# A change to a kernel

A Trainium2 kernel in Tile for eight cores. Each change is traced through the code before it is run; then its result is given, and at the end why.

## The inputs

From the reference program:

~~~python
kernel_name = 'mk_xattn_seq_d1_seqx_r4_088bf2'
~~~

The reference program's inputs, by name, type and shape, before any split over the cores:

~~~text
x: bfloat16 [8, 112, 320]
ctx_2048: bfloat16 [8, 375, 512]
fside_S_0: bfloat16 [112]
L0_xattn_W_q: bfloat16 [320, 320]
L0_xattn_W_k: bfloat16 [512, 320]
L0_xattn_W_v: bfloat16 [512, 320]
L0_xattn_W_k_ip: bfloat16 [512, 320]
L0_xattn_W_v_ip: bfloat16 [512, 320]
L0_xattn_W_out: bfloat16 [320, 320]
L0_xattn_b_out: bfloat16 [320]
~~~

## The kernel

This version passes the check below.

~~~python
import numpy as np
import ml_dtypes
from concourse import mybir
BF = mybir.dt.bfloat16
F32 = mybir.dt.float32
ACT = mybir.ActivationFunctionType
ALU = mybir.AluOpType
AX = mybir.AxisListType
B, S, C, T, E = 8, 112, 320, 375, 512
H, DH, NT = 20, 16, 4
TX = T - NT
CCH = [(0, 128), (128, 128), (256, 64)]
TCH = [(0, 128), (128, 128), (256, 115)]
TROW = [128, 128, 119]
CORES = ("core_a", "core_b", "hbm")
def input_shard_spec():
    return {"x": (CORES, None, None), "ctx_2048": (CORES, None, None)}
def _consts():
    m = np.zeros((128, 128 + 2 + 8 + 20), np.float32)
    m[:, :128] = np.eye(128)
    p = np.arange(128)
    m[:, 128] = 0.25 * ((p // 16) % 2 == 0)
    m[:, 129] = 0.25 * ((p // 16) % 2 == 1)
    m[p, 130 + p // 16] = 1.0
    return m
def kernel(tc, ins, outs):
    nc = tc.nc
    x, ctx, fs = ins["x"], ins["ctx_2048"], ins["fside_S_0"]
    wq, wk, wv = ins["L0_xattn_W_q"], ins["L0_xattn_W_k"], ins["L0_xattn_W_v"]
    wki, wvi, wo, bo = (ins["L0_xattn_W_k_ip"], ins["L0_xattn_W_v_ip"],
                        ins["L0_xattn_W_out"], ins["L0_xattn_b_out"])
    out = outs[0]
    cst_d = nc.inline_tensor(_consts().astype(ml_dtypes.bfloat16), name="cst")
    with tc.sbuf_pool(name="sb", bufs=1) as sb, tc.psum_pool(name="ps", bufs=1) as ps:
        def st(shape, dt, name):
            return sb.tile(shape, dt, name=name)
        def pt(tag, shape, dt=F32):
            return ps.tile(shape, dt, tag=tag, name=tag)
        cst = st([128, 158], BF, "cst_s")
        ident = cst[:, 0:128]
        cx = st([128, 3, E], BF, "cx")
        xs = st([S, C], BF, "xs")
        wqs = st([128, 3, C], BF, "wqs")
        wos = st([128, 3, C], BF, "wos")
        wks = st([128, 4, C], BF, "wks")
        wvs = st([128, 4, C], BF, "wvs")
        wkis = st([128, 4, C], BF, "wkis")
        wvis = st([128, 4, C], BF, "wvis")
        fss = st([S, 1], BF, "fss")
        bos = st([S, C], BF, "bos")
        for i in range(3):
            n = TROW[i]
            nc.sync.dma_start(out=cx[0:n, i, :], in_=ctx[0, i * 128:i * 128 + n, :])
        nc.scalar.dma_start(out=cst[:], in_=cst_d[:, :])
        nc.scalar.dma_start(out=xs[:], in_=x[0])
        r4 = lambda w: w[:, :].rearrange("(c p) f -> p c f", p=128)
        nc.sync.dma_start(out=wks[:], in_=r4(wk))
        nc.scalar.dma_start(out=wqs[:, 0:2, :], in_=wq[0:256, :].rearrange("(c p) f -> p c f", p=128))
        nc.scalar.dma_start(out=wqs[0:64, 2, :], in_=wq[256:320, :])
        nc.sync.dma_start(out=wvs[:], in_=r4(wv))
        nc.scalar.dma_start(out=wkis[:], in_=r4(wki))
        nc.sync.dma_start(out=wvis[:], in_=r4(wvi))
        nc.scalar.dma_start(out=wos[:, 0:2, :], in_=wo[0:256, :].rearrange("(c p) f -> p c f", p=128))
        nc.scalar.dma_start(out=wos[0:64, 2, :], in_=wo[256:320, :])
        nc.sync.dma_start(out=fss[:], in_=fs[:].unsqueeze(1))
        nc.sync.dma_start(out=bos[:], in_=bo[:].unsqueeze(0).broadcast_to([S, C]))
        textT = st([128, 4, T], BF, "textT")
        xT = st([128, 3, S], BF, "xT")
        for c in range(4):
            p = pt(f"S{c % 3}", [128, T], BF)
            for i in range(3):
                n = TROW[i]
                nc.tensor.transpose(p[:, i * 128:i * 128 + n], cx[0:n, i, c * 128:(c + 1) * 128], ident[0:n, 0:n])
            (nc.vector.tensor_copy if c % 2 else nc.scalar.copy)(textT[:, c, :], p[:])
        p = pt("A0", [128, 3, S], BF)
        for j, (o, n) in enumerate(CCH):
            nc.tensor.transpose(p[0:n, j, :], xs[:, o:o + n], ident[0:S, 0:S])
        nc.vector.tensor_copy(xT[:, 0:2, :], p[:, 0:2, :])
        nc.vector.tensor_copy(xT[0:64, 2, :], p[0:64, 2, :])
        qT = st([128, 3, S], BF, "qT")
        qB = st([128, 3, 4 * S], BF, "qB")
        kT = st([128, 3, TX], BF, "kT")
        nc.gpsimd.memset(qB[:], 0.0)
        for j, (o, n) in enumerate(CCH):
            p = pt("A1", [128, S])
            for k, (ko, kn) in enumerate(CCH):
                nc.tensor.matmul(p[0:n, :], lhsT=wqs[0:kn, k, o:o + n], rhs=xT[0:kn, k, :], start=k == 0, stop=k == 2)
            nc.scalar.copy(qT[0:n, j, :], p[0:n, :])
            for a in range(0, n, 32):
                pr = (a // 32) % 2
                for eo in range(2):
                    hs = (2 * pr + eo) * S
                    nc.vector.tensor_scalar(qB[a:a + 32, j, hs:hs + S], p[a:a + 32, :],
                                            cst[a:a + 32, 128 + eo:129 + eo], None, ALU.mult)
        for j, (o, n) in enumerate(CCH):
            p = pt(f"Y{j}", [128, TX])
            for c in range(4):
                nc.tensor.matmul(p[0:n, :], lhsT=wks[:, c, o:o + n], rhs=textT[:, c, 0:TX], start=c == 0, stop=c == 3)
            nc.scalar.copy(kT[0:n, j, :], p[0:n, :])
        G = st([128, 3, TX], BF, "G")
        VA = st([128, 3, H, DH + 1 + NT], BF, "VA")
        nc.gpsimd.memset(VA[:, :, :, DH:DH + 1], 1.0)
        n2p = pt("A0", [128, NT])
        ipsq = st([128, 4, NT], BF, "ipsq")
        ones = st([128, 128], BF, "ones")
        nc.gpsimd.memset(ones[:], 1.0)
        ipn = st([128, NT], F32, "ipn")
        nc.vector.tensor_tensor(ipsq[:], textT[:, :, TX:T], textT[:, :, TX:T], ALU.mult)
        for c in range(4):
            nc.tensor.matmul(n2p[:], lhsT=ones[:], rhs=ipsq[:, c, :], start=c == 0, stop=c == 3)
        nc.vector.tensor_scalar(ipn[:], n2p[:], 1e-24, None, ALU.max)
        cm = st([128, 80], F32, "cm")
        nc.gpsimd.memset(cm[:], -0.5)
        ipr = st([128, NT], F32, "ipr")
        nc.gpsimd.tensor_tensor(ipr[:], ipn[:], cm[:, 0:NT], ALU.pow)
        for i in range(3):
            o, n = TCH[i]
            p = pt(f"S{i}", [128, T - o])
            for c in range(4):
                nc.tensor.matmul(p[0:n, :], lhsT=textT[:, c, o:o + n], rhs=textT[:, c, o:T], start=c == 0, stop=c == 3)
            nc.vector.tensor_copy(G[0:n, i, o:o + n], p[0:n, 0:n])
            if i < 2:
                nc.scalar.mul(G[0:n, i, o + n:TX], p[0:n, n:TX - o], 2.0)
            nc.vector.scalar_tensor_tensor(
                VA[0:n, i, :, DH + 1:], p[0:n, TX - o:].unsqueeze(1).broadcast_to([n, H, NT]), 0.5,
                ipr[0:n, :].unsqueeze(1).broadcast_to([n, H, NT]), ALU.mult, ALU.mult)
        for i in range(3):
            o, n = TCH[i]
            p = pt(f"Y{i}", [128, C])
            for c in range(4):
                nc.tensor.matmul(p[0:n, :], lhsT=textT[:, c, o:o + n], rhs=wvs[:, c, :], start=c == 0, stop=c == 3)
            nc.vector.tensor_copy(VA[0:n, i, :, 0:DH], p[0:n, :].rearrange("p (h d) -> p h d", h=H))
        kB = st([128, 3, 32], BF, "kB")
        vB = st([128, 3, 80], BF, "vB")
        nc.gpsimd.memset(vB[:], 0.0)
        ipa = st([S, H, NT], F32, "ipa")
        vw = st([80, C], BF, "vw")
        for w, dst in ((wkis, 0), (wvis, 1)):
            p = pt("A0", [128, 3, NT])
            for j, (o, n) in enumerate(CCH):
                for c in range(4):
                    nc.tensor.matmul(p[0:n, j, :], lhsT=w[:, c, o:o + n], rhs=textT[:, c, TX:T], start=c == 0, stop=c == 3)
            for j, (o, n) in enumerate(CCH):
                nh = n // DH
                if dst == 0:
                    d = kB[0:n, j, 0:nh * NT]
                else:
                    d = vB[0:n, j, 32 * j:32 * j + nh * NT]
                nc.vector.tensor_tensor(
                    d.rearrange("p (h m) -> p h m", m=NT),
                    p[0:n, j, :].unsqueeze(1).broadcast_to([n, nh, NT]),
                    cst[0:n, 130:130 + nh].unsqueeze(2).broadcast_to([n, nh, NT]), ALU.mult)
        p = pt("A0", [S, 80])
        for j, (o, n) in enumerate(CCH):
            w = n // DH * NT
            nc.tensor.matmul(p[:, 32 * j:32 * j + w], lhsT=qT[0:n, j, :], rhs=kB[0:n, j, 0:w], start=True, stop=True)
        nc.vector.tensor_scalar(ipa[:].rearrange("p h m -> p (h m)"), p[:], 0.25, None, ALU.mult)
        p = pt("A1", [80, C])
        for j, (o, n) in enumerate(CCH):
            nc.tensor.matmul(p[:], lhsT=vB[0:n, j, :], rhs=wos[0:n, j, :], start=j == 0, stop=j == 2)
        nc.scalar.copy(vw[:], p[:])
        xb = st([S, C], F32, "xb")
        nc.gpsimd.tensor_tensor(xb[:], xs[:], bos[:], ALU.add)
        txt = st([S, H, DH], BF, "txt")
        pip = st([S, H, NT], BF, "pip")
        W4 = 4 * S
        def small(h0, nh, a, a0):
            def t(name, shape):
                return st(shape, F32, f"{name}{h0}")
            rD = t("rD", [S, nh, 1])
            nc.vector.reciprocal(rD[:], a[0:S, a0:a0 + nh, DH:DH + 1])
            nc.vector.tensor_tensor(txt[:, h0:h0 + nh, :], a[0:S, a0:a0 + nh, 0:DH],
                                    rD[:].broadcast_to([S, nh, DH]), ALU.mult)
            n1 = t("n1", [S, nh, 1])
            nc.vector.tensor_tensor(n1[:], a[0:S, a0:a0 + nh, 21:22], rD[:], ALU.mult)
            nc.vector.tensor_tensor(n1[:], n1[:], rD[:], ALU.mult)
            nc.vector.tensor_scalar(n1[:], n1[:], 1e-24, None, ALU.max)
            n2 = t("n2", [S, nh, 1])
            nc.gpsimd.tensor_tensor(n2[:], n1[:], cm[0:S, 0:nh].unsqueeze(2), ALU.pow)
            sm = t("sm", [S, nh, NT])
            nc.vector.tensor_tensor(n2[:], n2[:], rD[:], ALU.mult)
            nc.vector.tensor_tensor(sm[:], a[0:S, a0:a0 + nh, 17:21], n2[:].broadcast_to([S, nh, NT]), ALU.mult)
            nc.vector.tensor_tensor(sm[:], sm[:], ipa[:, h0:h0 + nh, :], ALU.add)
            mx = t("mx", [S, nh])
            nc.vector.tensor_reduce(mx[:], sm[:], AX.X, ALU.max)
            nc.vector.tensor_tensor(sm[:], sm[:], mx[:].unsqueeze(2).broadcast_to([S, nh, NT]), ALU.subtract)
            nc.scalar.activation(sm[:], sm[:], ACT.Exp)
            dn = t("dn", [S, nh])
            nc.vector.tensor_reduce(dn[:], sm[:], AX.X, ALU.add)
            nc.vector.reciprocal(dn[:], dn[:])
            nc.vector.tensor_scalar(dn[:], dn[:], fsf[:, 0:1], None, ALU.mult)
            nc.vector.tensor_tensor(pip[:, h0:h0 + nh, :], sm[:], dn[:].unsqueeze(2).broadcast_to([S, nh, NT]), ALU.mult)
        fsf = st([S, 1], F32, "fsf")
        nc.vector.tensor_copy(fsf[:], fss[:])
        eall = st([128, 5, 3, W4 + 16], BF, "eall")
        pall = st([128, 5, 3, W4 + 16], BF, "pall")
        nc.gpsimd.memset(eall[:, :, :, W4:], 0.0)
        nc.gpsimd.memset(pall[:, :, :, W4:], 0.0)
        for q in range(5):
            j, base = q // 2, 64 * (q % 2)
            es, pss = [], []
            for i in range(3):
                o, n = TCH[i]
                p = pt(f"S{i}", [128, W4])
                nc.tensor.matmul(p[0:n, :], lhsT=kT[base:base + 64, j, o:o + n], rhs=qB[base:base + 64, j, :], start=True, stop=True)
                e = eall[:, q, i, :]
                nc.scalar.activation(e[0:n, 0:W4], p[0:n, :], ACT.Exp)
                es.append(e)
            for jj in range(3):
                oj, nj = TCH[jj]
                p = pt(f"Y{jj}", [128, W4])
                for i in range(jj + 1):
                    n = TCH[i][1]
                    nc.tensor.matmul(p[0:nj, :], lhsT=G[0:n, i, oj:oj + nj], rhs=es[i][0:n, 0:W4], start=i == 0, stop=i == jj)
                pp = pall[:, q, jj, :]
                nc.vector.tensor_tensor(pp[0:nj, 0:W4], es[jj][0:nj, 0:W4], p[0:nj, :], ALU.mult)
                pss.append(pp)
            a = pt(f"A{q % 2}", [128, 4, 22])
            for h in range(4):
                for i in range(3):
                    n = TCH[i][1]
                    nc.tensor.matmul(a[:, h, 0:21], lhsT=es[i][0:n, h * S:h * S + 128], rhs=VA[0:n, i, 4 * q + h, :], start=i == 0, stop=i == 2)
            for h in range(4):
                for i in range(3):
                    n = TCH[i][1]
                    nc.tensor.matmul(a[:, h, 21:22], lhsT=pss[i][0:n, h * S:h * S + 128], rhs=ones[0:n, 0:1], start=i == 0, stop=i == 2)
            small(4 * q, 4, a, 0)
        txtT = st([128, 3, S], BF, "txtT")
        pipT = st([80, S], BF, "pipT")
        p = pt("S0", [128, 4, S], BF)
        tf = txt[:].rearrange("p h d -> p (h d)")
        for j, (o, n) in enumerate(CCH):
            nc.tensor.transpose(p[0:n, j, :], tf[:, o:o + n], ident[0:S, 0:S])
        nc.vector.tensor_copy(txtT[:, 0:2, :], p[:, 0:2, :])
        nc.vector.tensor_copy(txtT[0:64, 2, :], p[0:64, 2, :])
        p2 = pt("S1", [80, S], BF)
        nc.tensor.transpose(p2[:], pip[:].rearrange("p h m -> p (h m)"), ident[0:S, 0:S])
        nc.scalar.copy(pipT[:], p2[:])
        po = pt("S2", [S, C])
        for j, (o, n) in enumerate(CCH):
            nc.tensor.matmul(po[:], lhsT=txtT[0:n, j, :], rhs=wos[0:n, j, :], start=j == 0, stop=False)
        nc.tensor.matmul(po[:], lhsT=pipT[:], rhs=vw[:], start=False, stop=True)
        mine = st([S, C], BF, "mine")
        nc.vector.tensor_tensor(mine[:], po[:], xb[:], ALU.add)
        every = st([S, 8, C], BF, "every")
        with tc.collective(replica_groups=[list(range(8))], shared_outs=[every[:]], sems=1) as cc:
            (recv,) = cc.sems
            cc.remote_dma_broadcast_einops(every[:], mine[:], remote_sem=recv, repeat="R p f -> S p R f")
            cc.wait_inc(recv, 16, acquire=[every[:]])
        nc.sync.dma_start(out=out.rearrange("b s c -> s b c"), in_=every[:])
~~~

## The check

Each version is built for the chip and then run in the instruction-level simulator with its race detector on. The run must end, and the outputs must be finite and agree with the reference within bounds. A version can fail by a data race, a semaphore race, a deadlock, NaN or inf, wrong values, a read of memory that it has not written, or a refusal by the build. The simulator fills memory that was never written with NaN and refuses most reads of bytes that still belong to an earlier tile. Tile gives a tile its slot at its first write; tiles of one tag take their slots in the order in which the code first writes them, while other ready work may be reordered; a deadlock over slots is found when the kernel is built.

## Change 1, to the kernel above

~~~diff
--- before.py
+++ after.py
@@ -6,17 +6,24 @@
 ACT = mybir.ActivationFunctionType
 ALU = mybir.AluOpType
 AX = mybir.AxisListType
-B, S, C, T, E = 8, 112, 320, 375, 512
+ET = mybir.EngineType
+S, C, T, E = 112, 320, 375, 512
 H, DH, NT = 20, 16, 4
 TX = T - NT
-CCH = [(0, 128), (128, 128), (256, 64)]
+TP = 384
 TCH = [(0, 128), (128, 128), (256, 115)]
 TROW = [128, 128, 119]
+COFF = [0, 128, 192]
 CORES = ("core_a", "core_b", "hbm")
+BANK = 2048
+W4 = 4 * S
+QP = W4 + 16
+OP = 8 * S + 16
+LNS = float(2.0 ** 24)
 def input_shard_spec():
     return {"x": (CORES, None, None), "ctx_2048": (CORES, None, None)}
 def _consts():
-    m = np.zeros((128, 128 + 2 + 8 + 20), np.float32)
+    m = np.zeros((128, 140), np.float32)
     m[:, :128] = np.eye(128)
     p = np.arange(128)
     m[:, 128] = 0.25 * ((p // 16) % 2 == 0)
@@ -31,12 +38,15 @@
                         ins["L0_xattn_W_out"], ins["L0_xattn_b_out"])
     out = outs[0]
     cst_d = nc.inline_tensor(_consts().astype(ml_dtypes.bfloat16), name="cst")
+    V, A, P, M = nc.vector, nc.scalar, nc.gpsimd, nc.tensor
     with tc.sbuf_pool(name="sb", bufs=1) as sb, tc.psum_pool(name="ps", bufs=1) as ps:
         def st(shape, dt, name):
             return sb.tile(shape, dt, name=name)
-        def pt(tag, shape, dt=F32):
-            return ps.tile(shape, dt, tag=tag, name=tag)
-        cst = st([128, 158], BF, "cst_s")
+        cnt = [0]
+        def pt(bank, shape, dt=F32):
+            cnt[0] += 1
+            return ps.tile(shape, dt, name=f"ps{cnt[0]}", tag=f"ps{cnt[0]}", offset=bank * BANK)
+        cst = st([128, 140], BF, "cst_s")
         ident = cst[:, 0:128]
         cx = st([128, 3, E], BF, "cx")
         xs = st([S, C], BF, "xs")
@@ -48,200 +58,246 @@
         wvis = st([128, 4, C], BF, "wvis")
         fss = st([S, 1], BF, "fss")
         bos = st([S, C], BF, "bos")
+        warm = st([128, 512], BF, "warm")
+        tiny = st([128, 1], F32, "tiny")
+        textT = st([128, 4, TP], BF, "textT")
+        xT = st([128, 3, S], BF, "xT")
+        qT = st([128, 3, S], BF, "qT")
+        qB = st([128, 3, 2, S], BF, "qB")
+        kT = st([128, 3, TP], BF, "kT")
+        G = st([128, 3, TX], BF, "G")
+        VA = st([128, 3, H, DH + 1 + NT], BF, "VA")
+        ones = st([128, 128], BF, "ones")
+        eall = st([128, 3, 3, OP], BF, "eall")
+        pall = st([128, 5, 3, QP], BF, "pall")
+        kB = st([128, 3, 32], BF, "kB")
+        vB = st([128, 3, 80], BF, "vB")
+        r4 = lambda w: w[:, :].rearrange("(c p) f -> p c f", p=128)
+        nc.scalar.dma_start(out=cst[:], in_=cst_d[:, :])
         for i in range(3):
             n = TROW[i]
             nc.sync.dma_start(out=cx[0:n, i, :], in_=ctx[0, i * 128:i * 128 + n, :])
-        nc.scalar.dma_start(out=cst[:], in_=cst_d[:, :])
-        nc.scalar.dma_start(out=xs[:], in_=x[0])
-        r4 = lambda w: w[:, :].rearrange("(c p) f -> p c f", p=128)
-        nc.sync.dma_start(out=wks[:], in_=r4(wk))
-        nc.scalar.dma_start(out=wqs[:, 0:2, :], in_=wq[0:256, :].rearrange("(c p) f -> p c f", p=128))
-        nc.scalar.dma_start(out=wqs[0:64, 2, :], in_=wq[256:320, :])
+        nc.scalar.dma_start(out=wks[:], in_=r4(wk))
+        nc.sync.dma_start(out=xs[:], in_=x[0])
+        nc.sync.dma_start(out=wqs[:, 0:2, :], in_=wq[0:256, :].rearrange("(c p) f -> p c f", p=128))
+        nc.sync.dma_start(out=wqs[64:128, 2, :], in_=wq[256:320, :])
         nc.sync.dma_start(out=wvs[:], in_=r4(wv))
-        nc.scalar.dma_start(out=wkis[:], in_=r4(wki))
+        nc.sync.dma_start(out=wkis[:], in_=r4(wki))
         nc.sync.dma_start(out=wvis[:], in_=r4(wvi))
-        nc.scalar.dma_start(out=wos[:, 0:2, :], in_=wo[0:256, :].rearrange("(c p) f -> p c f", p=128))
-        nc.scalar.dma_start(out=wos[0:64, 2, :], in_=wo[256:320, :])
+        nc.sync.dma_start(out=wos[:, 0:2, :], in_=wo[0:256, :].rearrange("(c p) f -> p c f", p=128))
+        nc.sync.dma_start(out=wos[64:128, 2, :], in_=wo[256:320, :])
         nc.sync.dma_start(out=fss[:], in_=fs[:].unsqueeze(1))
         nc.sync.dma_start(out=bos[:], in_=bo[:].unsqueeze(0).broadcast_to([S, C]))
-        textT = st([128, 4, T], BF, "textT")
-        xT = st([128, 3, S], BF, "xT")
-        for c in range(4):
-            p = pt(f"S{c % 3}", [128, T], BF)
+        V.memset(warm[:], 0.0)
+        V.memset(tiny[:], 1.0)
+        P.memset(wqs[0:64, 2, :], 0.0)
+        P.memset(textT[:, :, T:TP], 0.0)
+        P.memset(ones[:], 1.0)
+        P.memset(vB[:], 0.0)
+        P.memset(VA[:, :, :, DH:DH + 1], 1.0)
+        P.memset(eall[:, :, :, 8 * S:], 0.0)
+        P.memset(pall[:, :, :, W4:], 0.0)
+        P.memset(wos[0:64, 2, :], 0.0)
+        with tc.manual_schedule(engines={ET.PE, ET.Activation, ET.DVE}):
+            A.activation(tiny[:], tiny[:], ACT.Ln)
+            A.activation(tiny[:], tiny[:], ACT.Exp)
+            wp = pt(7, [128, 512])
+            for _ in range(6):
+                M.matmul(wp[:], lhsT=warm[:, 0:128], rhs=warm[:], start=True, stop=True)
             for i in range(3):
                 n = TROW[i]
-                nc.tensor.transpose(p[:, i * 128:i * 128 + n], cx[0:n, i, c * 128:(c + 1) * 128], ident[0:n, 0:n])
-            (nc.vector.tensor_copy if c % 2 else nc.scalar.copy)(textT[:, c, :], p[:])
-        p = pt("A0", [128, 3, S], BF)
-        for j, (o, n) in enumerate(CCH):
-            nc.tensor.transpose(p[0:n, j, :], xs[:, o:o + n], ident[0:S, 0:S])
-        nc.vector.tensor_copy(xT[:, 0:2, :], p[:, 0:2, :])
-        nc.vector.tensor_copy(xT[0:64, 2, :], p[0:64, 2, :])
-        qT = st([128, 3, S], BF, "qT")
-        qB = st([128, 3, 4 * S], BF, "qB")
-        kT = st([128, 3, TX], BF, "kT")
-        nc.gpsimd.memset(qB[:], 0.0)
-        for j, (o, n) in enumerate(CCH):
-            p = pt("A1", [128, S])
-            for k, (ko, kn) in enumerate(CCH):
-                nc.tensor.matmul(p[0:n, :], lhsT=wqs[0:kn, k, o:o + n], rhs=xT[0:kn, k, :], start=k == 0, stop=k == 2)
-            nc.scalar.copy(qT[0:n, j, :], p[0:n, :])
-            for a in range(0, n, 32):
-                pr = (a // 32) % 2
-                for eo in range(2):
-                    hs = (2 * pr + eo) * S
-                    nc.vector.tensor_scalar(qB[a:a + 32, j, hs:hs + S], p[a:a + 32, :],
-                                            cst[a:a + 32, 128 + eo:129 + eo], None, ALU.mult)
-        for j, (o, n) in enumerate(CCH):
-            p = pt(f"Y{j}", [128, TX])
-            for c in range(4):
-                nc.tensor.matmul(p[0:n, :], lhsT=wks[:, c, o:o + n], rhs=textT[:, c, 0:TX], start=c == 0, stop=c == 3)
-            nc.scalar.copy(kT[0:n, j, :], p[0:n, :])
-        G = st([128, 3, TX], BF, "G")
-        VA = st([128, 3, H, DH + 1 + NT], BF, "VA")
-        nc.gpsimd.memset(VA[:, :, :, DH:DH + 1], 1.0)
-        n2p = pt("A0", [128, NT])
-        ipsq = st([128, 4, NT], BF, "ipsq")
-        ones = st([128, 128], BF, "ones")
-        nc.gpsimd.memset(ones[:], 1.0)
-        ipn = st([128, NT], F32, "ipn")
-        nc.vector.tensor_tensor(ipsq[:], textT[:, :, TX:T], textT[:, :, TX:T], ALU.mult)
-        for c in range(4):
-            nc.tensor.matmul(n2p[:], lhsT=ones[:], rhs=ipsq[:, c, :], start=c == 0, stop=c == 3)
-        nc.vector.tensor_scalar(ipn[:], n2p[:], 1e-24, None, ALU.max)
-        cm = st([128, 80], F32, "cm")
-        nc.gpsimd.memset(cm[:], -0.5)
-        ipr = st([128, NT], F32, "ipr")
-        nc.gpsimd.tensor_tensor(ipr[:], ipn[:], cm[:, 0:NT], ALU.pow)
-        for i in range(3):
-            o, n = TCH[i]
-            p = pt(f"S{i}", [128, T - o])
-            for c in range(4):
-                nc.tensor.matmul(p[0:n, :], lhsT=textT[:, c, o:o + n], rhs=textT[:, c, o:T], start=c == 0, stop=c == 3)
-            nc.vector.tensor_copy(G[0:n, i, o:o + n], p[0:n, 0:n])
-            if i < 2:
-                nc.scalar.mul(G[0:n, i, o + n:TX], p[0:n, n:TX - o], 2.0)
-            nc.vector.scalar_tensor_tensor(
-                VA[0:n, i, :, DH + 1:], p[0:n, TX - o:].unsqueeze(1).broadcast_to([n, H, NT]), 0.5,
-                ipr[0:n, :].unsqueeze(1).broadcast_to([n, H, NT]), ALU.mult, ALU.mult)
-        for i in range(3):
-            o, n = TCH[i]
-            p = pt(f"Y{i}", [128, C])
-            for c in range(4):
-                nc.tensor.matmul(p[0:n, :], lhsT=textT[:, c, o:o + n], rhs=wvs[:, c, :], start=c == 0, stop=c == 3)
-            nc.vector.tensor_copy(VA[0:n, i, :, 0:DH], p[0:n, :].rearrange("p (h d) -> p h d", h=H))
-        kB = st([128, 3, 32], BF, "kB")
-        vB = st([128, 3, 80], BF, "vB")
-        nc.gpsimd.memset(vB[:], 0.0)
-        ipa = st([S, H, NT], F32, "ipa")
-        vw = st([80, C], BF, "vw")
-        for w, dst in ((wkis, 0), (wvis, 1)):
-            p = pt("A0", [128, 3, NT])
-            for j, (o, n) in enumerate(CCH):
+                p = pt(i, [128, 4, 128], BF)
                 for c in range(4):
-                    nc.tensor.matmul(p[0:n, j, :], lhsT=w[:, c, o:o + n], rhs=textT[:, c, TX:T], start=c == 0, stop=c == 3)
-            for j, (o, n) in enumerate(CCH):
-                nh = n // DH
-                if dst == 0:
-                    d = kB[0:n, j, 0:nh * NT]
-                else:
-                    d = vB[0:n, j, 32 * j:32 * j + nh * NT]
-                nc.vector.tensor_tensor(
-                    d.rearrange("p (h m) -> p h m", m=NT),
-                    p[0:n, j, :].unsqueeze(1).broadcast_to([n, nh, NT]),
-                    cst[0:n, 130:130 + nh].unsqueeze(2).broadcast_to([n, nh, NT]), ALU.mult)
-        p = pt("A0", [S, 80])
-        for j, (o, n) in enumerate(CCH):
-            w = n // DH * NT
-            nc.tensor.matmul(p[:, 32 * j:32 * j + w], lhsT=qT[0:n, j, :], rhs=kB[0:n, j, 0:w], start=True, stop=True)
-        nc.vector.tensor_scalar(ipa[:].rearrange("p h m -> p (h m)"), p[:], 0.25, None, ALU.mult)
-        p = pt("A1", [80, C])
-        for j, (o, n) in enumerate(CCH):
-            nc.tensor.matmul(p[:], lhsT=vB[0:n, j, :], rhs=wos[0:n, j, :], start=j == 0, stop=j == 2)
-        nc.scalar.copy(vw[:], p[:])
-        xb = st([S, C], F32, "xb")
-        nc.gpsimd.tensor_tensor(xb[:], xs[:], bos[:], ALU.add)
-        txt = st([S, H, DH], BF, "txt")
-        pip = st([S, H, NT], BF, "pip")
-        W4 = 4 * S
-        def small(h0, nh, a, a0):
-            def t(name, shape):
-                return st(shape, F32, f"{name}{h0}")
-            rD = t("rD", [S, nh, 1])
-            nc.vector.reciprocal(rD[:], a[0:S, a0:a0 + nh, DH:DH + 1])
-            nc.vector.tensor_tensor(txt[:, h0:h0 + nh, :], a[0:S, a0:a0 + nh, 0:DH],
-                                    rD[:].broadcast_to([S, nh, DH]), ALU.mult)
-            n1 = t("n1", [S, nh, 1])
-            nc.vector.tensor_tensor(n1[:], a[0:S, a0:a0 + nh, 21:22], rD[:], ALU.mult)
-            nc.vector.tensor_tensor(n1[:], n1[:], rD[:], ALU.mult)
-            nc.vector.tensor_scalar(n1[:], n1[:], 1e-24, None, ALU.max)
-            n2 = t("n2", [S, nh, 1])
-            nc.gpsimd.tensor_tensor(n2[:], n1[:], cm[0:S, 0:nh].unsqueeze(2), ALU.pow)
-            sm = t("sm", [S, nh, NT])
-            nc.vector.tensor_tensor(n2[:], n2[:], rD[:], ALU.mult)
-            nc.vector.tensor_tensor(sm[:], a[0:S, a0:a0 + nh, 17:21], n2[:].broadcast_to([S, nh, NT]), ALU.mult)
-            nc.vector.tensor_tensor(sm[:], sm[:], ipa[:, h0:h0 + nh, :], ALU.add)
-            mx = t("mx", [S, nh])
-            nc.vector.tensor_reduce(mx[:], sm[:], AX.X, ALU.max)
-            nc.vector.tensor_tensor(sm[:], sm[:], mx[:].unsqueeze(2).broadcast_to([S, nh, NT]), ALU.subtract)
-            nc.scalar.activation(sm[:], sm[:], ACT.Exp)
-            dn = t("dn", [S, nh])
-            nc.vector.tensor_reduce(dn[:], sm[:], AX.X, ALU.add)
-            nc.vector.reciprocal(dn[:], dn[:])
-            nc.vector.tensor_scalar(dn[:], dn[:], fsf[:, 0:1], None, ALU.mult)
-            nc.vector.tensor_tensor(pip[:, h0:h0 + nh, :], sm[:], dn[:].unsqueeze(2).broadcast_to([S, nh, NT]), ALU.mult)
-        fsf = st([S, 1], F32, "fsf")
-        nc.vector.tensor_copy(fsf[:], fss[:])
-        eall = st([128, 5, 3, W4 + 16], BF, "eall")
-        pall = st([128, 5, 3, W4 + 16], BF, "pall")
-        nc.gpsimd.memset(eall[:, :, :, W4:], 0.0)
-        nc.gpsimd.memset(pall[:, :, :, W4:], 0.0)
-        for q in range(5):
-            j, base = q // 2, 64 * (q % 2)
-            es, pss = [], []
+                    M.transpose(p[:, c, 0:n], cx[0:n, i, c * 128:(c + 1) * 128], ident[0:n, 0:n])
+                (A.copy if i == 1 else V.tensor_copy)(textT[:, :, i * 128:i * 128 + n], p[:, :, 0:n])
+            n2p = pt(3, [128, NT])
+            ipsq = st([128, 4, NT], BF, "ipsq")
+            V.tensor_tensor(ipsq[:], textT[:, :, TX:T], textT[:, :, TX:T], ALU.mult)
+            gps = []
             for i in range(3):
                 o, n = TCH[i]
-                p = pt(f"S{i}", [128, W4])
-                nc.tensor.matmul(p[0:n, :], lhsT=kT[base:base + 64, j, o:o + n], rhs=qB[base:base + 64, j, :], start=True, stop=True)
-                e = eall[:, q, i, :]
-                nc.scalar.activation(e[0:n, 0:W4], p[0:n, :], ACT.Exp)
-                es.append(e)
-            for jj in range(3):
-                oj, nj = TCH[jj]
-                p = pt(f"Y{jj}", [128, W4])
-                for i in range(jj + 1):
-                    n = TCH[i][1]
-                    nc.tensor.matmul(p[0:nj, :], lhsT=G[0:n, i, oj:oj + nj], rhs=es[i][0:n, 0:W4], start=i == 0, stop=i == jj)
-                pp = pall[:, q, jj, :]
-                nc.vector.tensor_tensor(pp[0:nj, 0:W4], es[jj][0:nj, 0:W4], p[0:nj, :], ALU.mult)
-                pss.append(pp)
-            a = pt(f"A{q % 2}", [128, 4, 22])
-            for h in range(4):
-                for i in range(3):
-                    n = TCH[i][1]
-                    nc.tensor.matmul(a[:, h, 0:21], lhsT=es[i][0:n, h * S:h * S + 128], rhs=VA[0:n, i, 4 * q + h, :], start=i == 0, stop=i == 2)
-            for h in range(4):
-                for i in range(3):
-                    n = TCH[i][1]
-                    nc.tensor.matmul(a[:, h, 21:22], lhsT=pss[i][0:n, h * S:h * S + 128], rhs=ones[0:n, 0:1], start=i == 0, stop=i == 2)
-            small(4 * q, 4, a, 0)
-        txtT = st([128, 3, S], BF, "txtT")
-        pipT = st([80, S], BF, "pipT")
-        p = pt("S0", [128, 4, S], BF)
-        tf = txt[:].rearrange("p h d -> p (h d)")
-        for j, (o, n) in enumerate(CCH):
-            nc.tensor.transpose(p[0:n, j, :], tf[:, o:o + n], ident[0:S, 0:S])
-        nc.vector.tensor_copy(txtT[:, 0:2, :], p[:, 0:2, :])
-        nc.vector.tensor_copy(txtT[0:64, 2, :], p[0:64, 2, :])
-        p2 = pt("S1", [80, S], BF)
-        nc.tensor.transpose(p2[:], pip[:].rearrange("p h m -> p (h m)"), ident[0:S, 0:S])
-        nc.scalar.copy(pipT[:], p2[:])
-        po = pt("S2", [S, C])
-        for j, (o, n) in enumerate(CCH):
-            nc.tensor.matmul(po[:], lhsT=txtT[0:n, j, :], rhs=wos[0:n, j, :], start=j == 0, stop=False)
-        nc.tensor.matmul(po[:], lhsT=pipT[:], rhs=vw[:], start=False, stop=True)
-        mine = st([S, C], BF, "mine")
-        nc.vector.tensor_tensor(mine[:], po[:], xb[:], ALU.add)
+                p = pt(4 + i, [128, T - o])
+                gps.append(p)
+                for c in range(4):
+                    M.matmul(p[0:n, :], lhsT=textT[:, c, o:o + n], rhs=textT[:, c, o:T], start=c == 0, stop=c == 3)
+                V.tensor_copy(G[0:n, i, o:o + n], p[0:n, 0:n])
+                if i < 2:
+                    A.mul(G[0:n, i, o + n:TX], p[0:n, n:TX - o], 2.0)
+                if i == 0:
+                    for c in range(4):
+                        M.matmul(n2p[:], lhsT=ones[:], rhs=ipsq[:, c, :], start=c == 0, stop=c == 3)
+                    ipn = st([128, NT], F32, "ipn")
+                    V.tensor_scalar(ipn[:], n2p[:], 1e-24, None, ALU.max)
+                    ipl = st([128, NT], F32, "ipl")
+                    A.activation(ipl[:], ipn[:], ACT.Ln, scale=LNS)
+                    ipr = st([128, NT], F32, "ipr")
+                    A.activation(ipr[:], ipl[:], ACT.Exp, scale=-0.5)
+                V.scalar_tensor_tensor(
+                    VA[0:n, i, :, DH + 1:], p[0:n, TX - o:].unsqueeze(1).broadcast_to([n, H, NT]), 2048.0,
+                    ipr[0:n, :].unsqueeze(1).broadcast_to([n, H, NT]), ALU.mult, ALU.mult)
+            def kt(j):
+                p = pt(4 + j, [128, TP])
+                for c in range(4):
+                    M.matmul(p[:], lhsT=wks[:, c, COFF[j]:COFF[j] + 128], rhs=textT[:, c, :], start=c == 0, stop=c == 3)
+                (A.copy if j != 1 else V.tensor_copy)(kT[:, j, :], p[:])
+            kt(0)
+            p = pt(0, [128, 3, S], BF)
+            for j in range(3):
+                M.transpose(p[:, j, :], xs[:, COFF[j]:COFF[j] + 128], ident[0:S, 0:S])
+            V.tensor_copy(xT[:], p[:])
+            kt(1)
+            qp = pt(7, [128, 3, S])
+            for j in range(3):
+                for k in range(3):
+                    M.matmul(qp[:, j, :], lhsT=wqs[:, k, COFF[j]:COFF[j] + 128], rhs=xT[:, k, :], start=k == 0, stop=k == 2)
+            for eo in range(2):
+                V.tensor_scalar(qB[:, :, eo, :], qp[:], cst[:, 128 + eo:129 + eo], None, ALU.mult)
+            A.copy(qT[:], qp[:])
+            def rnd(o, i):
+                r0 = 2 if o == 2 else 0
+                p = pt(0, [128, 4, 512])
+                for r in range(r0, 4):
+                    M.matmul(p[:, r, 0:2 * S], lhsT=kT[32 * r:32 * r + 32, o, i * 128:i * 128 + 128],
+                             rhs=qB[32 * r:32 * r + 32, o, :, :].rearrange("p e s -> p (e s)"), start=True, stop=True)
+                nr = 4 - r0
+                n = TCH[i][1]
+                A.activation(eall[0:n, o, i, 0:nr * 2 * S].rearrange("p (r f) -> p r f", r=nr), p[0:n, r0:4, 0:2 * S], ACT.Exp)
+            def vproj(i):
+                o, n = TCH[i]
+                p = pt(4 + i, [128, C])
+                for c in range(4):
+                    M.matmul(p[0:n, :], lhsT=textT[:, c, o:o + n], rhs=wvs[:, c, :], start=c == 0, stop=c == 3)
+                V.tensor_copy(VA[0:n, i, :, 0:DH], p[0:n, :].rearrange("p (h d) -> p h d", h=H))
+            def eT(q, i, lo, n):
+                b = (q % 2) * W4
+                return eall[0:n, q // 2, i, b + lo:b + lo + (W4 if lo == 0 else 128)]
+            def yy(q):
+                for jj in range(3):
+                    oj, nj = TCH[jj]
+                    p = pt(4 + jj, [128, W4])
+                    for i in range(jj + 1):
+                        n = TCH[i][1]
+                        M.matmul(p[0:nj, :], lhsT=G[0:n, i, oj:oj + nj], rhs=eT(q, i, 0, n), start=i == 0, stop=i == jj)
+                    V.tensor_tensor(pall[0:nj, q, jj, 0:W4], eT(q, jj, 0, nj), p[0:nj, :], ALU.mult)
+            def av(q, a, a0):
+                for h in range(4):
+                    b = (q % 2) * W4 + h * S
+                    for i in range(3):
+                        n = TCH[i][1]
+                        M.matmul(a[:, a0 + h, 0:21], lhsT=eall[0:n, q // 2, i, b:b + 128], rhs=VA[0:n, i, 4 * q + h, :], start=i == 0, stop=i == 2)
+            def nn(q, a, a0):
+                for h in range(4):
+                    for i in range(3):
+                        n = TCH[i][1]
+                        M.matmul(a[:, a0 + h, 21:22], lhsT=pall[0:n, q, i, h * S:h * S + 128], rhs=ones[0:n, 0:1], start=i == 0, stop=i == 2)
+            rnd(0, 0)
+            kt(2)
+            rnd(0, 1)
+            vproj(0)
+            rnd(0, 2)
+            vproj(1)
+            vproj(2)
+            yy(0)
+            a1 = pt(7, [128, 16, 22])
+            rnd(1, 0)
+            av(0, a1, 0)
+            yy(1)
+            rnd(1, 1)
+            av(1, a1, 4)
+            nn(0, a1, 0)
+            ipa = st([S, H, NT], F32, "ipa")
+            vw = st([80, C], BF, "vw")
+            for w, isk in ((wkis, True), (wvis, False)):
+                p = pt(4, [128, 3, NT])
+                for j in range(3):
+                    for c in range(4):
+                        M.matmul(p[:, j, :], lhsT=w[:, c, COFF[j]:COFF[j] + 128], rhs=textT[:, c, TX:T], start=c == 0, stop=c == 3)
+                for j in range(3):
+                    if isk:
+                        lo, nh, d = 0, 8, kB[:, j, :]
+                    else:
+                        lo, nh = (64, 4) if j == 2 else (0, 8)
+                        d = vB[lo:128, j, 32 * j:32 * j + nh * NT]
+                    h0 = 130 + (lo // 16)
+                    V.tensor_tensor(
+                        d.rearrange("p (h m) -> p h m", m=NT),
+                        p[lo:128, j, :].unsqueeze(1).broadcast_to([128 - lo, nh, NT]),
+                        cst[lo:128, h0:h0 + nh].unsqueeze(2).broadcast_to([128 - lo, nh, NT]), ALU.mult)
+            p = pt(5, [S, 3, 32])
+            for j in range(3):
+                M.matmul(p[:, j, :], lhsT=qT[:, j, :], rhs=kB[:, j, :], start=True, stop=True)
+            V.tensor_scalar(ipa[:, 0:16, :].rearrange("p h m -> p (h m)"), p[:, 0:2, :].rearrange("p j f -> p (j f)"), 0.25, None, ALU.mult)
+            V.tensor_scalar(ipa[:, 16:20, :].rearrange("p h m -> p (h m)"), p[:, 2, 16:32], 0.25, None, ALU.mult)
+            p = pt(6, [80, C])
+            for j in range(3):
+                M.matmul(p[:], lhsT=vB[:, j, :], rhs=wos[:, j, :], start=j == 0, stop=j == 2)
+            A.copy(vw[:], p[:])
+            rnd(1, 2)
+            nn(1, a1, 4)
+            yy(2)
+            rnd(2, 0)
+            av(2, a1, 8)
+            yy(3)
+            rnd(2, 1)
+            av(3, a1, 12)
+            nn(2, a1, 8)
+            rnd(2, 2)
+            yy(4)
+            nn(3, a1, 12)
+            a2 = pt(0, [128, 4, 22])
+            av(4, a2, 0)
+            nn(4, a2, 0)
+            xb = st([S, C], F32, "xb")
+            P.tensor_tensor(xb[:], xs[:], bos[:], ALU.add)
+            txt = st([S, H, DH], BF, "txt")
+            pip = st([S, H, NT], BF, "pip")
+            fsf = st([S, 1], F32, "fsf")
+            V.tensor_copy(fsf[:], fss[:])
+            def small(h0, nh, a):
+                def t(name, shape):
+                    return st(shape, F32, f"{name}{h0}")
+                bc = lambda v: v[:].unsqueeze(2).broadcast_to([S, nh, NT])
+                rD = t("rD", [S, nh])
+                V.reciprocal(rD[:], a[0:S, :, DH])
+                n1 = t("n1", [S, nh])
+                V.tensor_tensor(n1[:], a[0:S, :, 21], rD[:], ALU.mult)
+                V.tensor_tensor(n1[:], n1[:], rD[:], ALU.mult)
+                V.tensor_scalar(n1[:], n1[:], 1e-24, None, ALU.max)
+                n2 = t("n2", [S, nh])
+                A.activation(n2[:], n1[:], ACT.Ln, scale=LNS)
+                A.activation(n2[:], n2[:], ACT.Exp, scale=-0.5)
+                V.tensor_tensor(txt[:, h0:h0 + nh, :], a[0:S, :, 0:DH],
+                                rD[:].unsqueeze(2).broadcast_to([S, nh, DH]), ALU.mult)
+                V.scalar_tensor_tensor(n2[:], n2[:], 4096.0, rD[:], ALU.mult, ALU.mult)
+                sm = t("sm", [S, nh, NT])
+                V.tensor_tensor(sm[:], a[0:S, :, 17:21], bc(n2), ALU.mult)
+                V.tensor_tensor(sm[:], sm[:], ipa[:, h0:h0 + nh, :], ALU.add)
+                mx = t("mx", [S, nh])
+                V.tensor_reduce(mx[:], sm[:], AX.X, ALU.max)
+                V.tensor_tensor(sm[:], sm[:], bc(mx), ALU.subtract)
+                A.activation(sm[:], sm[:], ACT.Exp)
+                dn = t("dn", [S, nh])
+                V.tensor_reduce(dn[:], sm[:], AX.X, ALU.add)
+                V.reciprocal(dn[:], dn[:])
+                V.scalar_tensor_tensor(pip[:, h0:h0 + nh, :], sm[:], fsf[:, 0:1], bc(dn), ALU.mult, ALU.mult)
+            small(0, 16, a1)
+            small(16, 4, a2)
+            txtT = st([128, 3, S], BF, "txtT")
+            pipT = st([80, S], BF, "pipT")
+            p = pt(1, [128, 3, S], BF)
+            tf = txt[:].rearrange("p h d -> p (h d)")
+            for j in range(3):
+                M.transpose(p[:, j, :], tf[:, COFF[j]:COFF[j] + 128], ident[0:S, 0:S])
+            V.tensor_copy(txtT[:], p[:])
+            p2 = pt(2, [80, S], BF)
+            M.transpose(p2[:], pip[:].rearrange("p h m -> p (h m)"), ident[0:S, 0:S])
+            V.tensor_copy(pipT[:], p2[:])
+            po = pt(3, [S, C])
+            for j in range(3):
+                M.matmul(po[:], lhsT=txtT[:, j, :], rhs=wos[:, j, :], start=j == 0, stop=False)
+            M.matmul(po[:], lhsT=pipT[:], rhs=vw[:], start=False, stop=True)
+            mine = st([S, C], BF, "mine")
+            V.tensor_tensor(mine[:], po[:], xb[:], ALU.add)
         every = st([S, 8, C], BF, "every")
         with tc.collective(replica_groups=[list(range(8))], shared_outs=[every[:]], sems=1) as cc:
             (recv,) = cc.sems
~~~

### Trace

1. The hunks, in order.
   - Constants: `CCH` and `B` go; `TP = 384`, `COFF = [0, 128, 192]`, `QP = 464`, `OP = 8 * S + 16 = 912` and `LNS = 2^24` arrive. `_consts` narrows to 140 columns.
   - `pt` now gives each PSUM tile its own tag and a fixed byte offset `bank * BANK`.
   - SBUF: `textT` and `kT` are 384 wide, `qB` is `[128,3,2,S]`, `eall` is `[128,3,3,OP]`, `pall` is `[128,5,3,QP]`. `wqs` and `wos` chunk 2 sit on partitions 64..127. Memsets move to the front.
   - DMAs are redistributed between the sync and scalar queues.
   - The body goes under `manual_schedule` for PE, Activation and DVE, with helpers `kt`, `rnd`, `vproj`, `eT`, `yy`, `av`, `nn`, `small`. `pow` becomes Ln then Exp.
   - The collective tail is unchanged.

2. Constants and names. Does a removed name survive? `CCH`, `cm` and `B` have no remaining use. `_consts` writes columns up to 130+7 = 137, inside 140. `cst[lo:128, h0:h0 + nh]` with lo=64 has h0=134 and reads 134..137. Closed.

3. Fixed banks. Can two live tiles overlap, or a wait point backwards?
   - Banks 0..2 hold the context transposes, read by the `textT` copies; bank 3 holds `n2p`, read by `ipn`; bank 0 then holds the `xT` transposes. All are consumed in code before `rnd(0,0)` takes banks 0..3 (4*512*4 = 8192 bytes).
   - Banks 4, 5, 6 go `gps`, `kt(0..2)`, `vproj(0..2)`, `yy`, then the ip products, then `yy` again. Each earlier tile's last reader stands earlier: `kt(2)` on bank 6 follows the `VA` write from `gps[2]`, and `vproj(2)` follows the `kT` copy of `kt(2)`.
   - Bank 7 goes `wp`, `qp`, `a1`. The last `qp` reader is `A.copy(qT[:], qp[:])`, before `av(0, a1, 0)`. `a1` stays to the end and nothing else names bank 7.
   - `a2` on bank 0 comes after `rnd(2, 2)`.
   Every wait points to earlier code, so program order on three engines gives no cycle.

4. Row tiles in `rnd`. Do four 32-row tiles write one bank? `p[:, r, 0:2 * S]` starts at r*2048 bytes, so tile r writes bank r. The Trainium skill's PSUM page warns of different row tiles in one bank × quadrant; here they have separate banks. Starts 0/32/64/96 are those the TensorE page allows. The ACT read of four banks follows all four writes, and the skill's advanced page permits one instruction reading several banks. Closed.

5. Overlapping chunk 2. Columns 192..319 land on partitions 0..127, so 256..319 land on 64..127.
   - `wqs[0:64, 2, :]` and `wos[0:64, 2, :]` are zeroed and the DMAs fill 64..127, so columns 192..255 are not counted twice.
   - For o=2, `r0 = 2` takes partitions 64..127: heads 16..19.
   - `kB[:, 2, 16:32]` holds heads 16..19, which `ipa[:, 16:20, :]` takes. `vB` takes rows 64..127 into columns 64..79 over a zeroed tile.
   Values agree.

6. Accumulation in `a1`. Does a later `start` erase an open group? Each head runs i=0,1,2 to the end before the next; `nn` opens column 21 as its own finished group. A `start` clears bits, not data. `qp` and the ip products are also sequential. Closed.

7. Ln and Exp. exp(-0.5*ln(2^24*v)) = v^-0.5/4096; times 2048 gives the old 0.5 factor, times 4096 gives 1 in `small`. The floor 1e-24*2^24 is about 1.7e-17, positive. `tiny` is set to 1.0 first. Closed.

8. Padded context. `textT[:, :, T:TP]` is zeroed; the copies end at 256+119 = 375. `kT` is written over 384 columns, and `rnd` with i=2 reads 256..383. The scores keep n=115 rows. An odd transpose count of 119 spoils only the following half-word, which the copy `p[:, :, 0:n]` omits. Closed.

9. `eall`: who writes each byte that `av` reads?
   - Writer: `eall[0:n, o, i, 0:nr * 2 * S]`. For o=0 and o=1, nr=4, so 0..895. For o=2, nr = 4-2 = 2, so only 0..447.
   - Pad: `P.memset(eall[:, :, :, 8 * S:], 0.0)` writes 896..911 for every o.
   - Reader: `b = (q % 2) * W4 + h * S`, then `eall[0:n, q // 2, i, b:b + 128]`.
   - q=0, h=3: 336..463; 448..463 belong to the next quad, written by the same ACT instruction. Good.
   - q=1, h=3: b = 448+336 = 784, to 911; 896..911 are the zeroed pad. Good.
   - q=3 is the same in o=1. Good.
   - q=4, h=0..2: the last end is 224+128 = 352. Good.
   - q=4, h=3: o=2, b=336, 336..463. Written are 0..447 and 896..911. Columns 448..463 of `eall[:, 2, i]` have no writer.

10. Does another line close that? The old code zeroed `eall[:, :, :, W4:]` per quad, which covered quad 4's pad. The new memset starts at 8*S for all three octets, and octet 2 holds only one quad. `rnd(2, i)` is the only other writer. So the matmul for `av(4, a2, 0)`, h=3, i=0 loads 16 stationary columns never written, on every schedule.

11. Does the junk reach the result? Stationary columns 112..127 map to partitions 112..127 of `a2[:, 3, 0:21]`, while `small(16, 4, a2)` reads `a[0:S, ...]`, partitions 0..111. The final values would be unaffected, yet the check counts a read of unwritten memory as a failure in itself.

12. Remaining reads. `pall[0:n, q, i, h * S:h * S + 128]` ends at 464 = `QP`; 448..463 are zeroed by `pall[:, :, :, W4:]`. `eT(4, i, 0, n)` reads 0..447. `txt` and `pip` get heads 0..15 and 16..19. `ones` and the 1.0 column of `VA` are set early. `xb` keeps its inputs. SBUF growth is small.

13. Weighing. Banks, groups, chunk overlap and scaling close. The one fault is deterministic: quad 4, head 3 reads `eall[:, 2, i, 448:464]` before any write. The forecast is a refusal as a read of unwritten memory. A report as NaN on the way is the nearest alternative, and a pass remains possible only if unread NaN rows go unnoticed.

Verdict before the run: it reads memory that it has not written, or goes out of bounds (chance of passing: 21 in 100).

### Result

The version read memory that it had not written, or went out of bounds.

~~~text
concourse.bass_interp.WorkerFailure: Worker process crashed during simulation: 1 (exit code 1), 2 (exit code 1), 3 (exit code 1), 4 (exit code 1), 5 (exit code 1), 6 (exit code 1), 7 (exit code 1), 8 (exit code 1)
Worker 1 raised RuntimeError: Attempt to read data for sbuf tensor eall_121 (id: 27) accessed memory that's partially uninitialized
(The other workers' errors are in this exception's `raised`, and on stderr.)
~~~

## Trying a fix

Steps 9 and 10 found this fault. The message names the tensor `eall_121`, which is `eall`, and "partially uninitialized" fits columns 448..463 of octet 2, read by `av(4, a2, 0)` at h=3. The message prints no columns. The repair must zero those 16.

~~~diff
--- before.py
+++ after.py
@@ -97,4 +97,5 @@
         P.memset(VA[:, :, :, DH:DH + 1], 1.0)
         P.memset(eall[:, :, :, 8 * S:], 0.0)
+        P.memset(eall[:, 2, :, W4:QP], 0.0)
         P.memset(pall[:, :, :, W4:], 0.0)
         P.memset(wos[0:64, 2, :], 0.0)
~~~

`QP` is `W4 + 16`, so the added memset writes 448..463 for all three chunks of octet 2, exactly up to the last column that quad 4 reads. `rnd(2, i)` stops at 447, so no byte has two writers. The `pall` reads already end inside a zeroed pad. No tile grows and the memset precedes the scheduled body. What remains is a fault later in the rewrite that the crash hid, in the fixed banks or the numerics. Chance of passing: 83 in 100.

The patched version passed the check.

The run confirms that zeroing columns 448..463 of octet 2 ends the refused read and that the later code passes; it was not run on a chip. The patch cures the fault and adds no wait between the scheduled engines' own instructions. It gives up nothing of the change. The pad at 896..911 of octet 2 stays zeroed, though no line reads it. By the code, narrowing the stationary reads in `av` to `S` columns and its outputs to partitions `0:S` would be another mend, so zeroing is not the only one; it was not run.

## Why change 1 failed

The rule, from the check, is that a plain matmul's read may not include unwritten bytes, even where no result uses them. Before the change every quad had its own slot and its own zeroed tail.

On a chip the stale bytes would be stationary columns 112..127. By `lhsT.T @ rhs` (the Trainium skill's TensorE page) they reach only partitions 112..127 of `a2`, and `small` reads `a[0:S]`, 0..111. Only the checker objects, by the code; not run on a chip.

The trace in hindsight. The forecast was right. Steps 9 and 10 decided it, and both hold when recounted. Step 11 recounts too: 128 - 112 = 16 partitions that `small` does not read. The result settles the doubt left in step 13: the simulator refused the read itself, so unread rows did not let it pass and no NaN report came first. Step 3's freedom from cycles rests on `manual_schedule` keeping program order, whose code is not printed; the patched version, which keeps those lines, agrees with it.

To carry over. When slots are merged so that one holds fewer parts than the others, recompute for the short slot where a fixed-width read overruns the written part, and check that those bytes are written before the read, by a zeroed pad for instance, and not only at the end of a full slot, or narrow the read.
